# A change to a kernel

A Trainium2 kernel in raw Bass. Each change is traced through the code before it is run; then its result is given, and at the end why.

## The inputs

From the reference program:

~~~python
kernel_name = 'mk_decoder_postln_d1_seqx_r8_d9b96c'
~~~

The reference program's inputs, by name, type and shape:

~~~text
x: float32 [1, 1024, 128]
ctx_1024: float32 [1, 6404, 128]
L0_attn_U: float32 [128, 32]
L0_xattn_Wq: float32 [128, 128]
L0_xattn_bq: float32 [128]
L0_xattn_Wk: float32 [128, 128]
L0_xattn_bk: float32 [128]
L0_xattn_Wv: float32 [128, 128]
L0_xattn_bv: float32 [128]
L0_xattn_Wo: float32 [128, 128]
L0_xattn_bo: float32 [128]
L0_ffn_clip_x: float32 [1]
L0_ffn_clip_down: float32 [1]
L0_ffn_w_gate: float32 [352, 128]
L0_ffn_w_up: float32 [352, 128]
L0_ffn_w_down: float32 [128, 352]
~~~

## The kernel

This version passes the check below. Parts that the changes do not touch are left out, as marked.

~~~python
import math
from contextlib import ExitStack
import concourse.bass as bass
from concourse import mybir
F32 = mybir.dt.float32
BF16 = mybir.dt.bfloat16
I32 = mybir.dt.int32
ALU = mybir.AluOpType
ACT = mybir.ActivationFunctionType
AX = mybir.AxisListType
P = 128
D = 128
R = 32
T = 1024
TQ = T // P
HQ = 512
S = 6404
NT = -(-S // P)
LAST = S - (NT - 1) * P
CT = 3
NC = NT // CT
CK = CT * P
H = 16
DH = D // H
G = 4
NG = H // G
R2 = 2
G2 = G // R2
KR = 59
W2 = P // R2
K_LOAD = 16 * 3 * R2
Q_LOAD = 16 * 4 * R2
BU = 3
KS = 4
BPC = CT * G // BU
NP = 8
VPC = 4
AHEAD = 5
V_AHEAD = 2 * VPC
DVE_ROWS = 5
PHASES = NG * (T // HQ)
LAST_UNITS = (CT - 1) * G + 1
LAST_BPC = LAST_UNITS // BU
BPP = (NC - 1) * BPC + LAST_BPC
BLOCKS = PHASES * BPP
I = 352
IT = -(-I // P)
ISPANS = [(P, 0, 2), (I - 2 * P, 2, 3)]
EPS = 1e-5
QMAX = 127.0
ROUND = 1.5 * 2.0 ** 23
SCORE_LIMIT = 60.0
SCALE = float(DH) ** -0.5
LOG2E = math.log2(math.e)
QSCALE = SCALE * LOG2E
EW = 512
EH = EW // 2
E_BLOCK = BPC - 2
E_UNITS = NC - 2
# ... lines 60 to 62 left out
E_MIN = -116.0
E_STEPS = 12
E_TAKEN = 4
assert NT == NC * CT and 2 * BPC == NP and NC % KS == 1 and NG % KS == 0 and LAST <= P // G
assert LAST_UNITS % BU == 0 and LAST_BPC == 3 and BLOCKS % NP == 0
def decoder_layer(nc, x, ctx_in, U, Wq, bq, Wk, bk, Wv, bv, Wo, bo, clip_x, clip_down,
                  w_gate, w_up, w_down, out, score_limit=SCORE_LIMIT):
    stack = ExitStack()
    with stack:
        def sb(name, shape, dt=F32):
            return stack.enter_context(nc.sbuf_tensor(name, shape, dt))
        def sem(name):
            return stack.enter_context(nc.semaphore(name))
        k_parts_dram = nc.dram_tensor("k_parts_dram", [NC, 3, P, CK], BF16, kind="Internal")
        q_parts_dram = nc.dram_tensor("q_parts_dram", [2, 3, P, HQ], BF16, kind="Internal")
        shift_dram = nc.dram_tensor("shift_dram", [2, NG, 3, G, HQ], BF16, kind="Internal")
        ps = stack.enter_context(nc.psum_tensor("ps", [P, 8, 512], F32))
        ACC = [6, 7]
# ... lines 81 to 118 left out
        ctx_nat = sb("ctx_nat", [P, 4, CT, D])
        ctx_t = sb("ctx_t", [P, 2, CK])
        kf = sb("kf", [P, 2, CK])
        bias_rows = sb("bias_rows", [2, D])
        bias_turned = sb("bias_turned", [2, D])
        k_parts = sb("k_parts", [P, 4, 3, CK], BF16)
        q_parts = sb("q_parts", [P, 2, 3, HQ], BF16)
        qf = sb("qf", [P, 2, HQ])
# ... lines 127 to 132 left out
        v_all = sb("v_all", [P, NT, H, DH + 1])
        k_op = sb("k_op", [P, KS, G2, CK], BF16)
        q_op = sb("q_op", [P, 2, G2, HQ], BF16)
        v_op = sb("v_op", [P, 2, CT, G * (DH + 1)])
# ... lines 137 to 164 left out
        gmax = sb("gmax", [P, 8])
        gmax_row = sb("gmax_row", [1, 2])
        act_s = sb("act_s", [P, 8])
        gu_s = sb("gu_s", [P, 2, IT])
        xq_t = sb("xq_t", [P, T], BF16)
        probs_flat = probs.rearrange("p n u t -> p (n u t)")
        attn_e = probs_flat[:, (NP * BU * 512 - TQ * T):].rearrange("p (j t) -> p j t", j=TQ)
        kr = probs[:, 0].rearrange("p u t -> p (u t)").rearrange("p (k t) -> p k t", k=4)
        hq = k_parts.rearrange("p a b c -> p (a b c)")[:, 0:IT * T].rearrange("p (i t) -> p i t", i=IT)
        silu = attn_e[:, 0:IT, :]
        h_f = attn_e[:, IT:2 * IT, :]
        x2_t = attn_e[:, 2 * IT, :]
        x_loaded, u_loaded, w_loaded, ffn_w_loaded = (
            sem("x_loaded"), sem("u_loaded"), sem("w_loaded"), sem("ffn_w_loaded"))
        ctx_loaded = [sem(f"ctx_loaded{i}") for i in range(4)]
        w_turned, wo_loaded, x1_bo_ready = sem("w_turned"), sem("wo_loaded"), sem("x1_bo_ready")
        consts_ready, pe_consts_ready = sem("consts_ready"), sem("pe_consts_ready")
        dve_step, act_step, pool_step = sem("dve_step"), sem("act_step"), sem("pool_step")
        pe_setup, dve_setup, act_setup = sem("pe_setup"), sem("dve_setup"), sem("act_setup")
        dist_done, attn_e_ready, attn_o_done = sem("dist_done"), sem("attn_e_ready"), sem("attn_o_done")
        ctx_turned, ctx_t_ready = sem("ctx_turned"), sem("ctx_t_ready")
        k_projected, v_projected = sem("k_projected"), sem("v_projected")
        kf_ready, k_hi_ready, k_r_ready, k_mid_ready = (
            sem("kf_ready"), sem("k_hi_ready"), sem("k_r_ready"), sem("k_mid_ready"))
        k_parts_ready, v_ready, k_abs_ready = sem("k_parts_ready"), sem("v_ready"), sem("k_abs_ready")
        k_parts_written = [sem(f"k_parts_written{i}") for i in range(4)]
        q_parts_ready, q_parts_written = sem("q_parts_ready"), sem("q_parts_written")
        zero_shift_written, shift_written = sem("zero_shift_written"), sem("shift_written")
        flag_ready = sem("flag_ready")
        k_loaded = [sem(f"k_loaded{i}") for i in range(KS)]
        q_loaded = [sem("q_loaded0"), sem("q_loaded1")]
        v_staged = sem("v_staged")
        scores_done, probs_ready, values_done = sem("scores_done"), sem("probs_ready"), sem("values_done")
        acc_step, e_step, e_probs = sem("acc_step"), sem("e_step"), sem("e_probs")
        e_pow_ready = sem("e_pow_ready")
        att_ready, o_written = sem("att_ready"), sem("o_written")
        g_k_loaded, g_q_loaded = sem("g_k_loaded"), sem("g_q_loaded")
        g_scores_done, g_max_taken = sem("g_scores_done"), sem("g_max_taken")
        g_turned, g_shift_step = sem("g_turned"), sem("g_shift_step")
        pe_tail, dve_tail, act_tail = sem("pe_tail"), sem("dve_tail"), sem("act_tail")
        out_written = sem("out_written")
        class Chain:
            def __init__(self, engine, semaphore):
                self.engine, self.semaphore, self.count = engine, semaphore, 0
            def step(self, instruction):
                self.count += 1
                instruction.then_inc(self.semaphore, 1)
                self.engine.wait_ge(self.semaphore, self.count)
        x_rows = x.rearrange("a (p j) d -> (a p) j d", j=TQ)
        out_rows = out.rearrange("a (p j) d -> (a p) j d", j=TQ)
        ctx_flat = ctx_in.rearrange("a s d -> (a s) d")
        ctx_rows = ctx_flat[0:(NT - 1) * P, :].rearrange("(p j) d -> p j d", j=NT - 1)
        def row_bc(ap):
            v = ap.rearrange("(a n) -> a n", a=1)
            return bass.AP(v.tensor, v.offset, [[0, P], [1, ap.shape[0]]])
        def e_count(ph, c):
            return ph * E_UNITS + max(c - 1, 0) + 1
        def e_low(ap):
            return ap.bitcast(mybir.dt.int16).rearrange("p (t w) -> p t w", w=2)[:, :, 0]
        block = stack.enter_context(nc.Block())
        def load_k(sp, slot, chunk, group, signal, counter=None, count=None):
            src = k_parts_dram[chunk, 0, group, :]
            rows = P // (NG * R2)
            starts = [sp.snap(src.offset + r * (rows * CK)) for r in range(R2)]
            if counter is not None:
                sp.wait_ge(counter, count)
            for r in range(R2):
                for a, b, parts in ((0, 24, 3), (24, 40, 2), (40, 56, 2)):
                    sp.dma_start(k_op[W2 * r + a:W2 * r + b, slot, :, :].rearrange("p i t -> p (i t)"),
                                 bass.AP(src.tensor, starts[r],
                                         [[P * CK, parts], [G2 * CK, DH], [1, G2 * CK]])
                                 ).then_inc(signal, 16)
        def load_q(sp, slot, half, group_rows, group, signal, counter=None, count=None):
            src = q_parts_dram[half, 0, group_rows, :]
            rows = P // (NG * R2)
            starts = [[sp.snap(src.offset + n * (P * HQ) + r * (rows * HQ)) for r in range(R2)]
                      for n in range(3)]
            if counter is not None:
                sp.wait_ge(counter, count)
            for r in range(R2):
                for n, (a, b, copies) in enumerate(((0, 24, 3), (24, 40, 2), (40, 56, 2))):
                    sp.dma_start(q_op[W2 * r + a:W2 * r + b, slot, :, :].rearrange("p i t -> p (i t)"),
                                 bass.AP(src.tensor, starts[n][r],
                                         [[0, copies], [G2 * HQ, DH], [1, G2 * HQ]])
                                 ).then_inc(signal, 16)
                sp.dma_start(q_op[W2 * r + 56:W2 * r + 59, slot, :, :].rearrange("p i t -> p (i t)"),
                             shift_dram[half, group, :, G2 * r:G2 * r + G2, :].rearrange("j i t -> j (i t)")
                             ).then_inc(signal, 16)
        def general_shift_sp(sp):
            with sp.Fori(0, 2) as half:
                with sp.Fori(0, NG) as g:
                    n = half * NG + g
                    load_q(sp, 0, half, bass.ds(g * 32, 32), g, g_q_loaded, g_turned, n + 1)
                    with sp.Fori(0, NC) as c:
                        load_k(sp, 1, c, bass.ds(g * 32, 32), g_k_loaded,
                               g_scores_done, n * (NC * G) + c * G + 1)
                    dst = shift_dram[half, g, 0, :, :]
                    offsets = [sp.snap(dst.offset + j * (G * HQ)) for j in range(3)]
                    sp.wait_ge(g_shift_step, 5 * n + 5)
                    for j in range(3):
                        sp.dma_start(bass.AP(dst.tensor, offsets[j], [[P, 4], [HQ, G], [1, P]]),
                                     shift_parts[:, j, :]).then_inc(shift_written, 16)
        def general_shift_dve(dve):
            with dve.Fori(0, 2 * NG) as n:
                dve.memset(row_max[:], -3.0e38).then_inc(g_max_taken, 1)
                with dve.Fori(0, NC) as c:
                    for k in range(G):
                        dve.wait_ge(g_scores_done, n * (NC * G) + c * G + (k + 2))
                        dve.wait_ge(g_max_taken, n * (2 * NC * G + 1) + c * (2 * G) + (2 * k + 1))
                        dve.tensor_reduce(chunk_max[:, :, k], ps[:, 0:4, 0:CK], AX.X, ALU.max
                                          ).then_inc(g_max_taken, 1)
                        dve.wait_ge(g_max_taken, n * (2 * NC * G + 1) + c * (2 * G) + (2 * k + 2))
                        dve.tensor_tensor(row_max[:, :, k], row_max[:, :, k], chunk_max[:, :, k],
                                          ALU.max).then_inc(g_max_taken, 1)
                dve.wait_ge(g_turned, n + 2)
                dve.tensor_scalar(shift_f[:, 0, :], ps[0:16, 4, 0:P], -1.0, None, ALU.mult
                                  ).then_inc(g_shift_step, 1)
                dve.wait_ge(g_shift_step, 5 * n + 1)
# ... lines 283 to 292 left out
        def general_shift_pe(pe):
            pe.sem_inc(g_scores_done, 1)
            pe.sem_inc(g_turned, 1)
            with pe.Fori(0, 2 * NG) as n:
                with pe.Fori(0, NC) as c:
                    pe.wait_ge(g_q_loaded, n * Q_LOAD + Q_LOAD)
                    pe.wait_ge(g_k_loaded, n * (K_LOAD * NC) + c * K_LOAD + K_LOAD)
                    for k in range(G):
                        a, i = W2 * (k // G2), k % G2
                        pe.wait_ge(g_max_taken, n * (2 * NC * G + 1) + c * (2 * G) + (2 * k + 1))
                        for j in range(4):
                            last = pe.matmul(ps[:, j, 0:CK], q_op[a:a + KR, 0, i, P * j:P * j + P],
                                             k_op[a:a + KR, 1, i, :], start=True, stop=True)
                        last.then_inc(g_scores_done, 1)
# ... lines 307 to 310 left out
        def _(sp):
            sp.dma_start(x_nat[:], x_rows).then_inc(x_loaded, 16)
            def load_ctx(c0, k):
                sp.dma_start(ctx_nat[:, k % 4], ctx_rows[:, bass.ds((c0 + k) * CT, CT), :]
                             ).then_inc(ctx_loaded[k % 4], 16)
            def store_k(c0, k):
                sp.wait_ge(k_parts_ready, c0 + (k + 1))
                sp.dma_start(k_parts_dram[c0 + k].rearrange("a p t -> p a t"), k_parts[:, k % 4]
                             ).then_inc(k_parts_written[k % 4], 16)
            for k in range(4):
                load_ctx(0, k)
# ... lines 322 to 337 left out
            sp.dma_start(shift_dram[:].rearrange("a g j k t -> (a g) (j k t)"),
                         bass.AP(zeros_bf[0:8, :].tensor, zeros_bf[0:8, :].offset,
                                 [list(zeros_bf[0:8, :].ap[0]), [0, 3 * G], [1, HQ]])
                         ).then_inc(zero_shift_written, 16)
            sp.wait_ge(k_parts_written[0], 16)
            load_k(sp, 0, 0, slice(0, 32), k_loaded[0])
            with sp.Fori(2, NC // 4) as r:
                c0 = r * 4
                for k in range(4):
                    sp.wait_ge(ctx_turned, c0 + (k - 3))
                    load_ctx(c0, k)
                    store_k(c0 - 8, k + 2)
            last = NC - 1
            sp.wait_ge(ctx_turned, last - 3)
            sp.dma_start(ctx_nat[:, 0, 0:CT - 1], ctx_rows[:, last * CT:last * CT + CT - 1, :]
                         ).then_inc(ctx_loaded[0], 16)
            tail = ctx_flat[S - P // G:S, :]
            sp.dma_start(ctx_nat[:, 0, CT - 1],
                         bass.AP(tail.tensor, tail.offset, [[0, G]] + [list(v) for v in tail.ap])
                         ).then_inc(ctx_loaded[0], 16)
            store_k(NC - 9, 2)
            for half in range(2):
                sp.wait_ge(q_parts_ready, half + 1)
                sp.dma_start(q_parts_dram[half].rearrange("a p t -> p a t"), q_parts[:, half]
                             ).then_inc(q_parts_written, 16)
            for c in range(NC - 6, NC - 4):
                store_k(c - c % 4, c % 4)
            sp.wait_ge(zero_shift_written, 16)
            sp.wait_ge(q_parts_written, 32)
            load_q(sp, 0, 0, slice(0, 32), 0, q_loaded[0])
            sp.wait_ge(scores_done, AHEAD)
            for c in range(1, KS):
                load_k(sp, c, c, slice(0, 32), k_loaded[c], k_parts_written[c], 16)
            for c in range(NC - 4, NC):
                store_k(c - c % 4, c % 4)
            def all_written():
                for slot in range(4):
                    sp.wait_ge(k_parts_written[slot], 16 * len(range(slot, NC, 4)))
            sp.wait_ge(flag_ready, 1)
            with sp.If(sp.value_load(flag[0:1, 0:1]) > 0):
                all_written()
                sp.wait_ge(k_loaded[1], K_LOAD)
                general_shift_sp(sp)
                sp.wait_ge(shift_written, 48 * 2 * NG)
                load_q(sp, 0, 0, slice(0, 32), 0, g_q_loaded, g_turned, 2 * NG + 1)
                load_k(sp, 1, 1, slice(0, 32), g_k_loaded, g_scores_done, 2 * NG * NC * G + 1)
            all_written()
            for ph in range(PHASES):
                half, g = divmod(ph, NG)
                f0 = ph * BPP
                def load(slot, before, chunk, group):
                    load_k(sp, slot, chunk, slice(32 * group, 32 * group + 32), k_loaded[slot],
                           scores_done, before + AHEAD)
                with sp.Fori(0, NC // KS - 1) as r:
                    for k in range(KS):
                        load((ph + k) % KS, f0 + r * (KS * BPC) + (k + 1) * BPC, r * KS + (k + KS), g)
                load(ph % KS, f0 + (NC - KS) * BPC, NC - 1, g)
                if ph < PHASES - 1:
                    after = (g + 1) % NG
                    load_q(sp, 1 - ph % 2, (ph + 1) // NG, slice(32 * after, 32 * after + 32), after,
                           q_loaded[1 - ph % 2])
                    for k in range(KS):
                        done = BPP if k == KS - 1 else (NC - KS + k + 1) * BPC
                        load((ph + 1 + k) % KS, f0 + done, k, after)
                if ph:
                    half, g = divmod(ph - 1, NG)
                    sp.wait_ge(att_ready, ph)
                    for k in range(G):
                        sp.dma_start(o_t[32 * g + DH * k:32 * g + DH * k + DH, HQ * half:HQ * half + HQ],
                                     att_rows[32 * k:32 * k + DH, :]).then_inc(o_written, 16)
            sp.wait_ge(dve_tail, TAIL_OUT)
            sp.dma_start(out_rows[:, 0:DVE_ROWS, :], res[:, 0:DVE_ROWS, :]).then_inc(out_written, 16)
            sp.wait_ge(out_written, 32)
        @block.gpsimd
        def _(pool):
            chain = Chain(pool, pool_step)
            chain.step(pool.memset(ident[:], 0.0))
            chain.step(pool.affine_select(out=ident[:], in_=ident[:], compare_op=ALU.not_equal,
                                          fill=1.0, base=0, pattern=[[-1, P]], channel_multiplier=1))
            pool.memset(n_sel[:], 0.0)
            pool.memset(two[:], 2.0)
            pool.memset(y_rhs[:], 0.0)
            chain.step(pool.memset(last_rows[:], 1.0))
# ... lines 421 to 426 left out
            for w, turned in ((wk_sb, wk_turned), (wq_sb, wq_turned), (bias_rows, bias_turned)):
                pool.wait_ge(w_loaded, W_LOADS)
                for r in range(R2):
                    pool.tensor_copy(
                        turned[:].rearrange("p (g r d i) -> p g r d i", g=NG, r=R2, i=G2)[:, :, r],
                        w[:].rearrange("p (g i r d) -> p g r d i", g=NG, r=R2, i=G2)[:, :, r]
                        ).then_inc(w_turned, 1)
            def third_part(c0, k):
                pool.wait_ge(k_mid_ready, c0 + (k + 1))
                pool.tensor_tensor(k_parts[:, k % 4, 2, :], kr[:, k % 4, :], k_parts[:, k % 4, 1, :],
                                   ALU.subtract).then_inc(k_parts_ready, 1)
# ... lines 438 to 444 left out
                                          channel_multiplier=-1))
            pool.memset(zeros_bf[:], 0.0)
            pool.memset(v_all[:, :, :, DH:DH + 1], 1.0)
            chain.step(pool.memset(k_op[:], 1.0))
            pool.tensor_copy(ident_bf[:], ident[:])
            pool.memset(q_op[:], 0.0).then_inc(consts_ready, 1)
            pool.memset(ones_row[:], 1.0)
            pool.memset(ones_sq[:], 1.0).then_inc(probs_ready, 2)
            for k in range(4):
                third_part(4, k)
            with pool.Fori(2, NC // 4) as r:
                for k in range(4):
                    third_part(r * 4, k)
            third_part(NC - 1, 0)
            pool.wait_ge(wo_loaded, 32)
            pool.wait_ge(dve_setup, V_X1)
            pool.tensor_tensor(
                x1_bo[:], x1[:],
                bass.AP(bo_bc[:].tensor, bo_bc[:].offset, [list(bo_bc[:].ap[0]), [0, TQ], [1, D]]),
                ALU.add).then_inc(x1_bo_ready, 1)
            def stage(slot, m, tile, head):
                pool.wait_ge(v_ready, NC + 1)
                pool.wait_ge(values_done, m * VPC + VPC)
                pool.tensor_copy(
                    v_op[:, slot].rearrange("p j (h d) -> p j h d", h=G),
                    v_all[:, bass.ds(tile, CT), head:head + G, :]).then_inc(v_staged, 1)
            def powers(ph, c):
                pool.wait_ge(e_step, E_STEPS * (e_count(ph, c) - 1) + 2)
                pool.tensor_scalar(e_pow[:], e_low(e_t[:]), float(2 ** 23), float(EXP2_LEAD),
                                   ALU.mult, ALU.add).then_inc(e_pow_ready, 1)
            for ph in range(PHASES):
                for c in range(NC):
                    m = ph * NC + c
                    stage(m % 2, m, c * CT, ph % NG * G)
                    if c != 1 and c < NC - 1:
                        powers(ph, c)
        @block.scalar
        def _(act):
            chain = Chain(act, act_step)
            act.dma_start(u_sb[:], U).then_inc(u_loaded, 16)
            act.dma_start(wk_sb[:], Wk).then_inc(w_loaded, 16)
            act.dma_start(bias_rows[0:1, :], bk.rearrange("(a n) -> a n", a=1)).then_inc(w_loaded, 16)
            act.dma_start(bias_rows[1:2, :], bq.rearrange("(a n) -> a n", a=1)).then_inc(w_loaded, 16)
            act.dma_start(wv_sb[:], Wv).then_inc(w_loaded, 16)
            act.dma_start(bv_bc[:], row_bc(bv)).then_inc(w_loaded, 16)
            act.dma_start(wq_sb[:], Wq).then_inc(w_loaded, 16)
            act.wait_ge(dve_setup, V_Y)
            act.activation(y_sq[:], y_rhs[0:R, :], ACT.Square).then_inc(act_setup, 1)
            def turn_ctx(c0, k, first):
                act.wait_ge(ctx_turned, c0 + (k + 1))
                if not (first and k < 2):
                    act.wait_ge(v_projected, c0 + (k - 1))
                act.activation(ctx_t[:, k % 2, :], ps[:, k % 2, 0:CK], ACT.Copy).then_inc(ctx_t_ready, 1)
            def whole(c0, k, first):
                act.wait_ge(k_projected, c0 + (k + 1))
                if not (first and k < 2):
                    act.wait_ge(k_r_ready, c0 + (k - 1))
                act.activation(kf[:, k % 2, :], ps[:, 2 + k % 2, 0:CK], ACT.Identity,
                               bias=bias_cols[:, 0:1]).then_inc(kf_ready, 1)
            def first_part(c0, k, first):
                if not first:
                    act.wait_ge(k_parts_written[k % 4], c0 * 4 + 16 * (k // 4))
                act.wait_ge(kf_ready, c0 + (k + 1))
                act.activation(k_parts[:, k % 4, 0, :], kf[:, k % 2, :], ACT.Copy
                               ).then_inc(k_hi_ready, 1)
            def second_part(c0, k):
                act.wait_ge(k_r_ready, c0 + (k + 1))
                act.activation(k_parts[:, k % 4, 1, :], kr[:, k % 4, :], ACT.Copy
                               ).then_inc(k_mid_ready, 1)
            def prepare(c0, k, first, fresh):
                if not fresh or k >= 1:
                    if first and k == 1:
                        act.wait_ge(dve_setup, V_BIAS)
                    whole(c0, k - 1, first)
                turn_ctx(c0, k, first)
                if not fresh or k >= 1:
                    first_part(c0, k - 1, first)
                if not fresh or k >= 2:
                    second_part(c0, k - 2)
# ... lines 524 to 561 left out
            act.wait_ge(k_parts_ready, NC)
            def exponentials(b, count, columns=BU * 512):
                act.wait_ge(scores_done, count)
                bank = BU * (b % 2)
                act.activation(probs[:, b % NP].rearrange("p u t -> p (u t)")[:, 0:columns],
                               ps[:, bank:bank + BU, :].rearrange("p u t -> p (u t)")[:, 0:columns],
                               ACT.Exp, scale=1.0 / LOG2E).then_inc(probs_ready, 1)
            def shared(s):
                return BU * 512 - EW if s == E_BLOCK else BU * 512
            for ph in range(PHASES):
                f = ph * BPP
                for s in range(BPC):
                    exponentials(f + s, f + (s + 1 + AHEAD), shared(s))
                for s in range(BPC, 2 * BPC):
                    exponentials(f + s, f + (s + 1 + AHEAD))
                with act.Fori(0, E_UNITS // 2) as r:
                    for s in range(2 * BPC, 4 * BPC):
                        exponentials(f + s, r * (2 * BPC) + (f + s + 1 + AHEAD), shared(s % BPC))
                for s in range((NC - 1) * BPC, BPP):
                    exponentials(f + s, f + (s + 1 + AHEAD))
            act.wait_ge(pe_tail, TAIL_ATT_T)
            act.activation(o_t[32 * (NG - 1):P, HQ:T], ps[32 * (NG - 1):P, 1, :], ACT.Copy
                           ).then_inc(act_tail, 1)
            act.preload_act_table(ACT.Sqrt)
            def norm(signal, target):
                act.wait_ge(dve_tail, signal)
                for j in range(DVE_ROWS, TQ):
                    last = act.activation(target[:, j, :], res[:, j, :], ACT.Identity,
                                          scale=rstd[:, j:j + 1], bias=shift[:, j:j + 1])
                return last
# ... lines 592 to 615 left out
        def spread(dve, js):
            for j in js:
                last = dve.bn_stats(stats[:, j, :], res[:, j, :])
            return last
        def moments(dve):
            for j in range(TQ):
                last = dve.bn_aggr(mean_var[:, j, :], stats[:, j, :])
            return last
        def normalise(dve, target, js):
            for j in js:
                last = dve.tensor_scalar(target[:, j, :], res[:, j, :], mean_var[:, j, 0:1],
                                         rstd[:, j:j + 1], ALU.subtract, ALU.mult)
            return last
        @block.vector
        def _(dve):
# ... lines 631 to 637 left out
            dve.tensor_copy(bias_cols[:, 0:1], ps[:, 5, 0:1])
            dve.tensor_scalar(bias_cols[:, 1:2], ps[:, 5, 1:2], QSCALE, None, ALU.mult
                              ).then_inc(dve_setup, 1)
            dve.tensor_copy(y_lhs[0:R, :], ps[0:R, 6:8, :].rearrange("p b t -> p (b t)")
                            ).then_inc(dve_setup, 1)
            def split(c0, k, first, between=None):
                kk = k % 2
                dve.wait_ge(v_projected, c0 + (k + 1))
                dve.tensor_tensor(
                    v_all[:, bass.ds((c0 + k) * CT, CT), :, 0:DH],
                    ps[:, 4 + kk, 0:CK].rearrange("p (j h d) -> p j h d", j=CT, d=DH),
                    bass.AP(bv_bc[:].tensor, bv_bc[:].offset,
                            [list(bv_bc[:].ap[0]), [0, CT], [DH, H], [1, DH]]),
                    ALU.add).then_inc(v_ready, 1)
                dve.wait_ge(kf_ready, c0 + (k + 1))
                dve.tensor_reduce(k_abs[:, bass.ds(c0 + k, 1)], kf[:, kk, :], AX.X, ALU.max,
                                  apply_absolute_value=True).then_inc(k_abs_ready, 1)
                if between is not None:
                    between()
                dve.wait_ge(k_hi_ready, c0 + (k + 1))
# ... lines 658 to 670 left out
            def ffn_weights():
# ... lines 672 to 677 left out
                for rows, a, b in ISPANS:
                    dve.tensor_scalar(w_gu_scale[0:rows, :, a:b], w_gu_max[0:rows, :, a:b], 1.0 / QMAX,
                                      None, ALU.mult)
                chain.step(dve.tensor_scalar(w_dn_s[:, 1:2], w_dn_s[:, 0:1], 1.0 / QMAX, None, ALU.mult))
                for rows, a, b in ISPANS:
                    dve.reciprocal(w_gu_inv[0:rows, :, a:b], w_gu_scale[0:rows, :, a:b])
# ... lines 684 to 693 left out
                for w, _, q in each:
                    last = dve.tensor_scalar(q, w, ROUND, None, ALU.subtract)
                dve.tensor_scalar(dn_diag[:], ident[:], w_dn_s[:, 1:2], None, ALU.mult)
                chain.step(last)
            ffn_weights()
# ... lines 699 to 725 left out
            dve.wait_ge(act_setup, ACT_SIG)
            chain.step(dve.tensor_scalar(sig[:], sig[:], 1.0, None, ALU.add))
            chain.step(dve.reciprocal(sig[:], sig[:]))
            chain.step(dve.tensor_scalar(sig[:], sig[:], 1.0 / QMAX, None, ALU.mult))
            split(4, 3, False)
            with dve.Fori(2, NC // 4) as r:
                for k in range(4):
                    split(r * 4, k, False)
            def largest():
                dve.wait_ge(k_abs_ready, NC)
                dve.tensor_reduce(kq_max[:, 0:1], k_abs[:], AX.X, ALU.max)
                chain.step(dve.tensor_reduce(kq_max[:, 1:2], q_abs[:], AX.X, ALU.max))
                dve.tensor_tensor(kq_max[:, 2:3], kq_max[:, 0:1], kq_max[:, 1:2], ALU.mult
                                  ).then_inc(dve_setup, 1)
# ... lines 740 to 745 left out
            chain.step(dve.tensor_reduce(bound[:, H:H + 1], bound[:, 0:H], AX.X, ALU.max))
            dve.tensor_scalar(flag[:], bound[:, H:H + 1], score_limit * LOG2E, None, ALU.is_gt
                              ).then_inc(flag_ready, 1)
            dve.wait_ge(flag_ready, 1)
            with dve.If(dve.value_load(flag[0:1, 0:1]) > 0):
                general_shift_dve(dve)
            dve.tensor_tensor(v_all[:, NT - 1].rearrange("p (g k) d -> p g k d", k=G),
                              v_all[:, NT - 1].rearrange("p (g k) d -> p g k d", k=G),
                              bass.AP(last_rows[:].tensor, last_rows[:].offset,
                                      [list(last_rows[:].ap[0]), [0, NG], [1, G], [0, DH + 1]]),
                              ALU.mult).then_inc(v_ready, 1)
            def add_acc(ph):
                dve.wait_ge(values_done, V_AHEAD + VPC * NC * (ph + 1))
                acc_chain.step(dve.tensor_copy(acc_sb[:], ps[:, ACC[0], :]))
                acc_chain.step(dve.tensor_tensor(acc_sb[:], acc_sb[:], ps[:, ACC[1], :], ALU.add))
            acc_chain = Chain(dve, acc_step)
            halves = (slice(0, EH), slice(EH, EW))
            def take(ph, c):
                block = ph * BPP + c * BPC + E_BLOCK
                bank = BU * (block % 2) + BU - 1
                done = E_STEPS * (e_count(ph, c) - 1)
                dve.wait_ge(scores_done, block + 1 + AHEAD)
                for cols in halves:
                    score = ps[:, bank, 512 - EW + cols.start:512 - EW + cols.stop]
# ... lines 770 to 794 left out
            def turn_acc():
                acc_chain.step(dve.transpose(acc_t[:].rearrange("p n d -> p (n d)"), acc_sb[:]))
                acc_chain.step(dve.reciprocal(att_rden[:], acc_t[:, :, DH]))
                acc_chain.step(dve.tensor_tensor(
                    acc_t[:, :, 0:DH], acc_t[:, :, 0:DH],
                    bass.AP(att_rden[:].tensor, att_rden[:].offset,
                            [list(att_rden[:].ap[0]), [1, HQ // R], [0, DH]]), ALU.mult))
# ... lines 802 to 815 left out
            for b in range(2):
# ... lines 817 to 822 left out
                if b == 0:
                    add_acc(PHASES - 1)
                    dve.wait_ge(pe_tail, TAIL_ACC_T)
                    turned = ps[:, 0, :].rearrange("p (j k d) -> p j k d", j=4, k=G)
                    acc_chain.step(dve.reciprocal(last_rden[:], turned[:, :, :, DH]))
                    rden = last_rden[:].rearrange("p j k -> p (j k)")
                    dve.tensor_tensor(
                        last_att[:], turned[:, :, :, 0:DH],
                        bass.AP(rden.tensor, rden.offset, [list(rden.ap[0]), [G, 4], [1, G], [0, DH]]),
                        ALU.mult).then_inc(att_ready, 1)
                    dve.wait_ge(pe_tail, TAIL_DN_BC)
# ... lines 834 to 844 left out
            def norm(std, target):
                dve.wait_ge(act_tail, std)
                chain.step(dve.reciprocal(rstd[:], rstd[:]))
                dve.scalar_tensor_tensor(out=shift[:], in0=mean_var[:, :, 0], scalar=-1.0, in1=rstd[:],
                                         op0=ALU.mult, op1=ALU.mult).then_inc(dve_tail, 1)
                normalise(dve, target, range(DVE_ROWS)).then_inc(dve_tail, 1)
            norm(ACT_STD2, x2)
            dve.wait_ge(dve_tail, TAIL_X2)
            dve.wait_ge(act_tail, ACT_X2)
            def global_scale(column, signal):
                dve.wait_ge(pe_tail, signal)
                dve.tensor_reduce(gmax_row[:, column:column + 1], ps[0:1, 2, 0:P], AX.X, ALU.max
                                  ).then_inc(dve_tail, 1)
                dve.wait_ge(pe_tail, signal + 1)
                chain.step(dve.tensor_scalar(act_s[:, 2 * column:2 * column + 1], ps[:, 2, P:P + 1],
                                             sig[:, column:column + 1], None, ALU.mult))
                dve.reciprocal(act_s[:, 2 * column + 1:2 * column + 2],
                               act_s[:, 2 * column:2 * column + 1]).then_inc(dve_tail, 1)
# ... lines 863 to 869 left out
            for rows, a, b in ISPANS:
                dve.tensor_scalar(gu_s[0:rows, :, a:b], w_gu_scale[0:rows, :, a:b],
                                  act_s[0:rows, 0:1], None, ALU.mult)
            dve.wait_ge(act_tail, ACT_XR)
            chain.step(dve.tensor_scalar(xq_t[:, HQ:T], x2_t[:, HQ:T], ROUND, QMAX, ALU.subtract,
                                         ALU.min))
            dve.tensor_scalar(xq_t[:], xq_t[:], -QMAX - 1.0, None, ALU.max).then_inc(dve_tail, 1)
            for rows, a, b in ISPANS:
                for i in range(a, b):
# ... lines 879 to 894 left out
            for rows, i in ((P, 0), (P, 1), (I - 2 * P, 2)):
                if i:
                    dve.wait_ge(act_tail, ACT_HR + i - 1)
                chain.step(dve.tensor_scalar(hq[0:rows, i, :], h_f[0:rows, i, :], ROUND, QMAX,
                                             ALU.subtract, ALU.min))
                dve.tensor_scalar(hq[0:rows, i, :], hq[0:rows, i, :], -QMAX - 1.0, None, ALU.max
                                  ).then_inc(dve_tail, 1)
            for b in range(2):
                js = slice(4 * b, 4 * b + 4)
                dve.wait_ge(pe_tail, TAIL_DOWN + b)
                chain.step(dve.scalar_tensor_tensor(
                    out=res[:, js, :], in0=ps[:, b, :].rearrange("p (j d) -> p j d", j=4),
                    scalar=act_s[:, 2:3],
                    in1=bass.AP(dn_bc[:].tensor, dn_bc[:].offset, [list(dn_bc[:].ap[0]), [0, 4], [1, D]]),
                    op0=ALU.mult, op1=ALU.mult))
                chain.step(dve.tensor_tensor(res[:, js, :], res[:, js, :], x2[:, js, :], ALU.add))
# ... lines 911 to 915 left out
        def _(pe):
# ... lines 917 to 926 left out
            last.then_inc(pe_setup, 1)
            pe.wait_ge(w_turned, 3 * R2)
            pe.transpose(ps[:, 5, 0:2], bias_turned[:], ident[0:2, 0:2]).then_inc(pe_setup, 1)
            def turn(c0, k, first):
                pe.wait_ge(ctx_loaded[k % 4], c0 * 4 + 16)
                if not (first and k < 2):
                    pe.wait_ge(ctx_t_ready, c0 + (k - 1))
                for j in range(CT):
                    last = pe.transpose(ps[:, k % 2, P * j:P * j + P], ctx_nat[:, k % 4, j, :], ident[:])
                last.then_inc(ctx_turned, 1)
            def project(c0, k, first):
                pe.wait_ge(ctx_t_ready, c0 + (k + 1))
                if not (first and k < 2):
                    pe.wait_ge(kf_ready, c0 + (k - 1))
                    pe.wait_ge(v_ready, c0 + (k - 1))
                pe.matmul(ps[:, 2 + k % 2, 0:CK], wk_turned[:], ctx_t[:, k % 2, :],
                          start=True, stop=True).then_inc(k_projected, 1)
                for j in range(CT):
                    last = pe.matmul(ps[:, 4 + k % 2, P * j:P * j + P],
                                     ctx_t[:, k % 2, P * j:P * j + P], wv_sb[:], start=True, stop=True)
                last.then_inc(v_projected, 1)
            def prepare(c0, k):
                turn(c0, k, False)
                project(c0, k - 1, False)
# ... lines 951 to 969 left out
            def attend(j):
                pe.wait_ge(attn_e_ready, j + 1)
                for b in range(2):
                    last = pe.matmul(ps[:, 4 + b, :], x_nat[:, j, :], attn_e[:, j, HQ * b:HQ * b + HQ],
                                     start=(j == 0), stop=(j == TQ - 1), skip_group_check=True)
                if j == TQ - 1:
                    last.then_inc(attn_o_done, 1)
# ... lines 977 to 1014 left out
            pe.matmul(ps[:, ACC[1], :], ident_bf[:], k_op[:, 1].rearrange("p i t -> p (i t)")[:, 0:HQ],
                      start=True, stop=True).then_inc(scores_done, AHEAD)
            pe.wait_ge(ctx_loaded[0], 16 * (NC // 4) + 32)
            pe.wait_ge(ctx_t_ready, NC - 2)
# ... lines 1019 to 1026 left out
            with pe.If(pe.value_load(flag[0:1, 0:1]) > 0):
                general_shift_pe(pe)
                pe.wait_ge(g_q_loaded, Q_LOAD * (2 * NG + 1))
                pe.wait_ge(g_k_loaded, K_LOAD * (2 * NG * NC + 1))
            pe.wait_ge(v_ready, NC)
            pe.wait_ge(kf_ready, NC)
            def score(kslot, q, bank, j, k, a):
                i, r = divmod(k, R2)
                return pe.matmul(ps[a:a + P // G, bank, :],
                                 k_op[W2 * r:W2 * r + KR, kslot, i, P * j + a:P * j + a + P // G],
                                 q_op[W2 * r:W2 * r + KR, q, i, :], start=True, stop=True,
                                 skip_group_check=True)
            def scores(kslot, q, ph, last_chunk, s):
                banks = [BU * ((ph * BPP + s) % 2) + u for u in range(BU)]
                packed = last_chunk and s == LAST_BPC - 1
                if packed:
                    for k in range(0, G, R2):
                        score(kslot, q, banks[BU - 1], CT - 1, k, P // G * k)
                for u in range(BU - packed):
                    j, k = divmod(s * BU + u, G)
                    for a in range(0, P, P // G):
                        last = score(kslot, q, banks[u], j, k, a)
                if packed:
                    for k in range(1, G, R2):
                        last = score(kslot, q, banks[BU - 1], CT - 1, k, P // G * k)
                last.then_inc(scores_done, 1)
            def values(slot, first_block, j, last_chunk, count=1, first=False, a=0, b=HQ):
                packed = last_chunk and j == CT - 1
                for k in range(G):
                    block, u = divmod(j * G + (0 if packed else k), BU)
                    for h in range(R2):
                        if packed and h != k // G2:
                            continue
                        last = pe.matmul(ps[32 * k:32 * k + DH + 1, ACC[h], a:b],
                                         v_op[W2 * h:W2 * h + W2, slot, j, (DH + 1) * k:(DH + 1) * (k + 1)],
                                         probs[W2 * h:W2 * h + W2, (first_block + block) % NP, u, a:b],
                                         start=first, stop=True, skip_group_check=True)
                last.then_inc(values_done, count)
            def chunk(ph, c, i=None, reach=0):
                m = ph * NC + c
                q = ph % 2
                f = ph * BPP + c * BPC
                def at(count, step):
                    return count if i is None else pe.to_reg(i * (reach * step) + count)
                def wait(signal, count):
                    if i is not None:
                        pe.wait_ge(consts_ready, 1)
                    pe.wait_ge(signal, count)
                for s in range(LAST_BPC if c == NC - 1 else BPC):
                    if s == 0 and c:
                        wait(e_step, at(E_STEPS * (e_count(ph, c - 1) - 1) + E_TAKEN,
                                        E_STEPS))
                    wait(probs_ready, at(f + s + 1, BPC))
                    scores(m % KS, q, ph, c == NC - 1, s)
                    if s == 2 and m + 1 < PHASES * NC:
                        wait(k_loaded[(m + 1) % KS], at(K_LOAD * ((m + 1) // KS + 1), K_LOAD // KS))
                    if m == 0:
                        continue
                    slot = 1 - m % 2
                    if s == 0:
                        wait(v_staged, at(m, 1))
                    if c == 0:
                        if s < CT:
                            values(slot, f - LAST_BPC, s, True, count=2 if s == 1 else 1)
                    elif c == NC - 1:
                        if s == 2:
                            pe.wait_ge(e_probs, 2 * e_count(ph, c - 1))
                        values(slot, f - BPC, s, False, count=2 if s == 1 else 1)
                    elif s == 0:
                        if c == 1 and ph:
                            pe.wait_ge(acc_step, ACC_STEPS * (ph - 1) + 2)
                        values(slot, f - BPC, 0, False, first=c == 1)
                    elif s == 3:
                        wait(e_probs, at(2 * e_count(ph, c - 1), 2))
                        values(slot, f - BPC, 2, False)
                    else:
                        values(slot, f - BPC, 1, False, a=(s - 1) * (HQ // 2), b=s * (HQ // 2))
            pe.wait_ge(k_loaded[0], K_LOAD)
            for ph in range(PHASES):
                pe.wait_ge(q_loaded[ph % 2], Q_LOAD * (ph // 2 + 1))
                chunk(ph, 0)
                chunk(ph, 1)
                with pe.Fori(0, (NC - 5) // KS) as i:
                    for c in range(2, 2 + KS):
                        chunk(ph, c, i, KS)
                for c in range(NC - 3, NC):
                    chunk(ph, c)
            def project_out(half):
                for st in range(4):
                    j = 4 * half + st
                    last = pe.matmul(ps[:, WO_BANKS[half], P * st:P * st + P],
                                     o_t[:, P * j:P * j + P], wo_sb[:], start=True, stop=True)
                last.then_inc(pe_tail, 1)
            pe.wait_ge(o_written, 16 * G * NG)
            pe.wait_ge(probs_ready, BLOCKS + 1)
            project_out(0)
            pe.wait_ge(v_staged, PHASES * NC)
            for j in range(CT):
                pe.wait_ge(probs_ready, BLOCKS + min(j + 1, 2))
                values((PHASES * NC - 1) % 2, BLOCKS - LAST_BPC, j, True, count=2 if j == 1 else 1)
            pe.wait_ge(acc_step, LAST_ACC)
            for j in range(4):
# ... lines 1129 to 1142 left out
            last.then_inc(pe_tail, 1)
            pe.wait_ge(att_ready, PHASES)
            for st in range(4):
                last = pe.matmul(ps[32 * (NG - 1):P, 1, P * st:P * st + P],
                                 last_att[:, st].rearrange("p k d -> p (k d)"), ident[:],
                                 start=True, stop=True)
            last.then_inc(pe_tail, 1)
            pe.wait_ge(act_tail, 1)
            pe.wait_ge(o_written, 16 * G * (PHASES - 1))
            project_out(1)
            pe.wait_ge(dve_tail, TAIL_X2)
            pe.wait_ge(act_tail, ACT_X2)
            for j in range(TQ):
                pe.transpose(ps[:, j // 4, P * (j % 4):P * (j % 4) + P], x2[:, j, :], ident[:])
            def spread_max(column, at, first):
                pe.wait_ge(dve_tail, at)
                pe.transpose(ps[0:1, 2, 0:P], gmax[:, column:column + 1], ident[:]).then_inc(pe_tail, 1)
                pe.wait_ge(dve_tail, at + 1)
                pe.matmul(ps[:, 2, P:P + 1], ones_row[:], gmax_row[:, first:first + 1], start=True,
                          stop=True).then_inc(pe_tail, 1)
# ... lines 1163 to 1184 left out
W_LOADS = 16 * 6
FFN_LOADS = 16 * 7
SETUP_XT, SETUP_YT, SETUP_BIAS, SETUP_NROW, SETUP_NCOL, SETUP_OT, SETUP_X1T = 1, 2, 3, 4, 5, 6, 7
SETUP_Q = 8
SETUP_BOUND = 10
ACC_STEPS = 5
LAST_ACC = ACC_STEPS * (PHASES - 1) + 2
V_XT, V_Y, V_BIAS, V_YL, V_NROW, V_NORMS, V_RES, V_VAR, V_X1, V_KQ = 1, 2, 3, 4, 5, 6, 7, 8, 9, 10
ACT_SIG, ACT_OT, ACT_STD1, ACT_X1T, ACT_Q = 2, 3, 4, 5, 6
TAIL_WO, TAIL_ACC_T, TAIL_ATT_T = (1, 6), 2, 5
TAIL_DN_BC, TAIL_W_T, TAIL_MAX2, TAIL_GU, TAIL_MAX3, TAIL_DOWN = 3, 4, 7, 9, 15, 17
WO_BANKS = [2, 6]
TAIL_VAR2, TAIL_NORM2, TAIL_X2, TAIL_GM2, TAIL_S2, TAIL_XQ = 4, 7, 8, 9, 11, 12
TAIL_GU_FREE = 12
TAIL_GM3, TAIL_S3, TAIL_HQ, TAIL_VAR3, TAIL_NORM3, TAIL_OUT = 16, 18, 19, 22, 23, 24
ACT_STD2, ACT_X2, ACT_XR, ACT_SILU, ACT_HR, ACT_STD3, ACT_OUT = 2, 3, 4, 5, 8, 10, 11
_INS = ['x', 'ctx_1024', 'L0_attn_U', 'L0_xattn_Wq', 'L0_xattn_bq', 'L0_xattn_Wk', 'L0_xattn_bk',
        'L0_xattn_Wv', 'L0_xattn_bv', 'L0_xattn_Wo', 'L0_xattn_bo', 'L0_ffn_clip_x',
        'L0_ffn_clip_down', 'L0_ffn_w_gate', 'L0_ffn_w_up', 'L0_ffn_w_down']
def kernel(**inputs):
# ... lines 1205 to 1210 left out
    for name in _INS:
        a = _np.ascontiguousarray(inputs[name])
        arrays[f"in_{name}_dram"] = a
        args.append(nc.dram_tensor(f"in_{name}_dram", a.shape, _mybir.dt.from_np(a.dtype),
                                   kind="ExternalInput").ap())
    args.append(nc.dram_tensor("out_0_dram", (1, T, D), F32, kind="ExternalOutput").ap())
# ... lines 1217 to 1220 left out
~~~

## The check

Each version is built for the chip and then run in the instruction-level simulator with its race detector on. The run must end, and the outputs must be finite and agree with the reference within bounds. A version can fail by a data race, a semaphore race, a deadlock, NaN or inf, wrong values, a read of memory that it has not written, or a refusal by the build. The simulator fills memory that was never written with NaN and refuses most reads of bytes that still belong to an earlier tile.

## Change 1, to the kernel above

~~~diff
--- before.py
+++ after.py
@@ -192,6 +192,7 @@
         zero_shift_written, shift_written = sem("zero_shift_written"), sem("shift_written")
         flag_ready = sem("flag_ready")
         k_loaded = [sem(f"k_loaded{i}") for i in range(KS)]
+        k_second_loaded = [sem(f"k_second_loaded{i}") for i in range(KS)]
         q_loaded = [sem("q_loaded0"), sem("q_loaded1")]
         v_staged = sem("v_staged")
         scores_done, probs_ready, values_done = sem("scores_done"), sem("probs_ready"), sem("values_done")
@@ -222,13 +223,13 @@
         def e_low(ap):
             return ap.bitcast(mybir.dt.int16).rearrange("p (t w) -> p t w", w=2)[:, :, 0]
         block = stack.enter_context(nc.Block())
-        def load_k(sp, slot, chunk, group, signal, counter=None, count=None):
+        def load_k(sp, slot, chunk, group, signal, counter=None, count=None, halves=range(R2)):
             src = k_parts_dram[chunk, 0, group, :]
             rows = P // (NG * R2)
-            starts = [sp.snap(src.offset + r * (rows * CK)) for r in range(R2)]
+            starts = {r: sp.snap(src.offset + r * (rows * CK)) for r in halves}
             if counter is not None:
                 sp.wait_ge(counter, count)
-            for r in range(R2):
+            for r in halves:
                 for a, b, parts in ((0, 24, 3), (24, 40, 2), (40, 56, 2)):
                     sp.dma_start(k_op[W2 * r + a:W2 * r + b, slot, :, :].rearrange("p i t -> p (i t)"),
                                  bass.AP(src.tensor, starts[r],
@@ -387,7 +388,7 @@
                 f0 = ph * BPP
                 def load(slot, before, chunk, group):
                     load_k(sp, slot, chunk, slice(32 * group, 32 * group + 32), k_loaded[slot],
-                           scores_done, before + AHEAD)
+                           scores_done, before + AHEAD, range(1))
                 with sp.Fori(0, NC // KS - 1) as r:
                     for k in range(KS):
                         load((ph + k) % KS, f0 + r * (KS * BPC) + (k + 1) * BPC, r * KS + (k + KS), g)
@@ -472,9 +473,18 @@
                 pool.wait_ge(e_step, E_STEPS * (e_count(ph, c) - 1) + 2)
                 pool.tensor_scalar(e_pow[:], e_low(e_t[:]), float(2 ** 23), float(EXP2_LEAD),
                                    ALU.mult, ALU.add).then_inc(e_pow_ready, 1)
+            def load_second(m):
+                ph, c = divmod(m + KS - 1, NC)
+                slot, g = (m + KS - 1) % KS, ph % NG
+                load_k(pool, slot, c, slice(32 * g, 32 * g + 32), k_second_loaded[slot], scores_done,
+                       m // NC * BPP + m % NC * BPC + AHEAD, range(1, R2))
+            for slot in range(4):
+                pool.wait_ge(k_parts_written[slot], 16 * len(range(slot, NC, 4)))
             for ph in range(PHASES):
                 for c in range(NC):
                     m = ph * NC + c
+                    if 1 <= m <= PHASES * NC - KS:
+                        load_second(m)
                     stage(m % 2, m, c * CT, ph % NG * G)
                     if c != 1 and c < NC - 1:
                         powers(ph, c)
@@ -1079,7 +1089,10 @@
                     wait(probs_ready, at(f + s + 1, BPC))
                     scores(m % KS, q, ph, c == NC - 1, s)
                     if s == 2 and m + 1 < PHASES * NC:
-                        wait(k_loaded[(m + 1) % KS], at(K_LOAD * ((m + 1) // KS + 1), K_LOAD // KS))
+                        n, half_load = (m + 1) // KS, K_LOAD // R2
+                        wait(k_loaded[(m + 1) % KS], at(K_LOAD + half_load * n, half_load // KS))
+                        if n:
+                            wait(k_second_loaded[(m + 1) % KS], at(half_load * n, half_load // KS))
                     if m == 0:
                         continue
                     slot = 1 - m % 2
~~~

### Trace

1. Hunks in order.
   - Four new semaphores `k_second_loaded[0..3]`.
   - `load_k` gains `halves`. `starts` becomes a dict, and only the chosen r is loaded: k_op rows 0..55 for r=0, rows 64..119 for r=1.
   - The phase-loop `load` on sp passes `range(1)`, so it adds 48 to `k_loaded[slot]` instead of 96.
   - Pool gains `load_second(m)`, waits on `k_parts_written`, and a call for 1 <= m <= PHASES*NC-KS.
   - The PE `chunk` wait is split: `k_loaded` with new counts, and `if n:` a wait on `k_second_loaded`.

2. Constants.
   - NT = 51, CT = 3, NC = 17, KS = 4, BU = 3, BPC = 4, LAST_BPC = 3, BPP = 67, PHASES = 8.
   - K_LOAD = 96, half_load = 48, half_load//KS = 12.
   - `at(count, step)` with reach = KS gives count + i*4*step, so 48 is added per Fori trip. Four chunks further is one more load of the same slot, so the step is right.

3. First-trip loads. The early calls `load_k(sp, 0, 0, ...)` and `load_k(sp, c, c, ...)` keep the default `halves=range(R2)`. Each of the first four chunks puts 96 on `k_loaded[slot]`. Later loads add 48, so chunk x = m+1 with n = x//4 needs 96 + 48n there. The code waits `K_LOAD + half_load * n`, which agrees. `pe.wait_ge(k_loaded[0], K_LOAD)` for chunk 0 still sees 96. The sp wait on `k_loaded[1]` in the flagged path also refers to a full load.

4. Which chunk does pool load, and is the slot free?
   - `load_second(1)`: m+3 = 4, slot 0, wait scores_done >= 4 + 5 = 9. Chunk 0 made 4 blocks after the 5 from AHEAD, so its reads are over.
   - m = 17: chunk 20, slot 0, wait 67 + 0 + 5 = 72, covering chunk 16 (the last of phase 0).
   - m = 132: chunk 135, slot 3, the last one.
   - Chunks 4..135 are covered once each, and the counts match those on sp (for instance f0 + BPC + AHEAD for k=0). The write-after-read order against earlier scores holds.

5. Do the DRAM reads on pool come after the stores? Pool waits `16 * len(range(slot, NC, 4))`: 80 for slot 0 and 64 for the others. These are full counts of all stores, the same expression as `all_written` on sp. Those stores follow `k_parts_ready`, whose pool part `third_part(NC - 1, 0)` is issued earlier in pool's program. The last stores on sp wait for scores_done >= AHEAD, which PE gives before the chunks. No cycle appears here.

6. Can pool block PE? In pool's order, m=1 comes as load_second(1), then stage(1). The load needs chunk 0's scores, and chunk 0 (m == 0) takes no `v_staged`. PE's chunk 1 needs `v_staged` >= 1, from stage(0), already issued. Chunk 2 needs stage(1), which needs chunk 0 only. In general the load before stage(m) needs chunk m-1, and chunk m+1 needs stage(m). Powers for chunk m-1 are likewise issued before load_second(m); the `take` lines are partly left out, but the order is compatible with what is printed. No hang follows.

7. Legality. A DMA issued from gpsimd is ordinary, and the operands are bf16 on both sides, so no cast arises. Rows 64..119 and the pattern are those the sp form used. Four more semaphores stay below the 256 on the core, of which some are reserved, by the printed list. `consts_ready`, on pool itself, follows the k_op memset, and the PE and sp sequences come much later.

8. Now the new PE wait by hand. `n` is a Python integer, calculated from m at trip 0 of the Fori, and `if n:` decides at build time whether the instruction exists in the loop body. The loop is `with pe.Fori(0, (NC - 5) // KS) as i`, three trips, c = 2..5. For ph = 0:
   - c = 2: m+1 = 3, n = 0. `if n:` is false, so no wait on `k_second_loaded[3]` is emitted.
   - c = 3: m+1 = 4, n = 1, wait 48 + 48i on slot 0.
   - c = 4: m+1 = 5, slot 1, the same.
   - c = 5: m+1 = 6, slot 2, the same.

9. Is the omission harmless? At trip 0 the body c = 2 prepares chunk 3, which was loaded whole on `k_loaded[3]`, so nothing is needed. At trip 1 it stands for m = 6 and prepares chunk 7, whose rows 64..119 come from pool's load_second(4). At trip 2 it prepares chunk 11, from load_second(8). Both need 48 and 96 on `k_second_loaded[3]`, and neither wait exists. Its `k_loaded[3]` wait, 96 + 48i, counts only sp's half.

10. Does another wait close it for chunk 7? PE's chunk 7 reads `k_op[W2 * r:W2 * r + KR, kslot, i, ...]` with r = 1, rows 64..122, slot 3. Candidates before it:
   - `v_staged` counts: stage(4) follows load_second(4) in pool's program, but that shows the DMA was issued, not that it landed.
   - `k_second_loaded[0..2]`: the counts awaited by then belong to other DMAs, those of load_second(1) to load_second(3), issued before load_second(4). The Trainium skill's DMA page says that two DMAs are not ordered by sharing a queue, and that only the full semaphore count shows landed data.
   - `probs_ready`, `e_step` and `e_probs` come from compute engines that never wait on slot 3's load.

   So the DMA write and the PE reads have no ordering edge. Chunk 15 (m = 14, outside the Fori, n = 3) does wait 144, but that comes after the reads of 7 and 11. In later phases, c = 2 of ph = 1 has m+1 = 20, n = 5, and the wait exists.

11. Pool's DMA for chunk 11 overwrites slot 3 rows 64..119 after scores_done only. The finding of step 10 is a memory race on k_op.

12. Weighing. The counts, slots and DRAM ordering close; the build has no evident complaint and no cycle appears. The missing `k_second_loaded[3]` wait for chunks 7 and 11 in phase 0 is structural, present on every schedule. Even if timing lets the data land early, the race detector should find the unordered write and read. Stale finite values would be the secondary effect. The forecast is a data race on k_op slot 3, second half.

Verdict before the run: it fails with a data race (chance of passing: 4 in 100).

### Result

The version failed with a data race.

~~~text
RaceCondition: Single-core race (core 0)
READ(k_op) without proper synchronization with prior op WRITE(k_op) that updates k_second_loaded3 to 16, but this READ only waited on k_second_loaded3 >= 0. The prior op is SDMA packets on SWDGE queue 0 (qPoolDynamic) engines 5,6,7 (#9 on engine 0).
Prior Instruction I-1257 :  PL DMACopy wait:S[scores_done]>=21 out=[dt.bfloat16@k_op_set+198912:[[3072, 24], [1, 1], [1, 768]]] in=[dt.bfloat16@k_parts_dram_set+1038336:[[49152, 3], [768, 8], [1, 768]]] queue=qPoolDynamic mode=Copy oob_is_err=True cce_op=AluOpType.bypass single_packet=False ant_dge_precooked=False  update:S[k_second_loaded3]+=16
Current Instruction I-7891 :  PE Matmult out=[dt.float32@ps_set+512:[[4096, 32], [1, 512]]] in=[dt.bfloat16@q_op_set+131072:[[2048, 59], [1, 512]], dt.bfloat16@k_op_set+198912:[[3072, 59], [1, 32]]] start_tensor_calc=True stop_tensor_calc=True tile_size=(64, 32) tile_position=(64, 0) 
~~~

## Trying a fix

Steps 8 to 10 found it: the PE read of `k_op` waited on `k_second_loaded3 >= 0`, while the pool DMA behind `scores_done>=21` is `load_second(4)`, filling chunk 7. A repair must emit the wait in the loop body although `n` is 0 at trip 0.

~~~diff
--- before.py
+++ after.py
@@ -1092,5 +1092,5 @@
                         n, half_load = (m + 1) // KS, K_LOAD // R2
                         wait(k_loaded[(m + 1) % KS], at(K_LOAD + half_load * n, half_load // KS))
-                        if n:
+                        if n or i is not None:
                             wait(k_second_loaded[(m + 1) % KS], at(half_load * n, half_load // KS))
                     if m == 0:
~~~

In phase 0 the body for c = 2 now waits for 0, 48 and 96 on `k_second_loaded[3]`, which covers chunks 3, 7 and 11; chunk 15 already waits for 144. Each later pool write follows `scores_done`, so the writes are ordered too. The zero count is met at once, and pool needs only the scores of chunk m-1, so no cycle arises. The remaining risks are a register built from a zero base and a fault hidden behind the first race. Chance of passing: 88 in 100.

The patched version passed the check.

The run confirms that the emitted wait on `k_second_loaded[3]` removes the race and that its zero base at trip 0 builds and passes; the patched version was not run on a chip. The patch cures the fault. It takes back no part of the change: trip 0 passes at once, and trips 1 and 2 wait only for data that the next chunk reads. The printed code shows no other place to mend.

## Why change 1 failed

The rule is on the Trainium skill's DMA page: the full count of a DMA's semaphore shows that its data has landed, and an intermediate value does not; PE read chunk 7's rows with nothing awaited on `k_second_loaded[3]`. At chunk 7 a chip could multiply with chunk 3's old rows; the load's lead of about three chunks may often hide it (not run). Before the change, all six of sp's DMAs for a chunk counted on `k_loaded`, and PE awaited the whole 96 with no test of `n`.

The trace in hindsight. The forecast of a data race was right, and by the reported cause. Steps 8 to 10 decided it, and they hold.

The first run got as far as I-7891 without a refused build or a hang, which supports steps 6 and 7 up to chunk 7; step 6 leaned in part on left-out `take` lines. The patched version ran to the end with the same pool order, so no cycle was hidden behind the race.

In the patched version PE awaits 48 on `k_second_loaded[3]` before chunk 7's scores, and pool issues chunk 11's load after those scores.

To carry over. When a wait inside a hardware loop body is emitted under a Python condition computed for the first trip, test the condition for every trip. If the first trip needs no wait but later ones do, the wait is missing from all of them.
